# A change to a kernel

A Trainium2 kernel in raw Bass. Each change is traced through the code before it is run; then its result is given, and at the end why.

## The kernel

This version passes the check below. Parts that the changes do not touch are left out, as marked.

~~~python
from contextlib import ExitStack
import concourse.bass as bass
from concourse import mybir
ALU = mybir.AluOpType
ACT = mybir.ActivationFunctionType
AX = mybir.AxisListType
F32 = mybir.dt.float32
F16 = mybir.dt.float16
BF16 = mybir.dt.bfloat16
I32 = mybir.dt.int32
P = 128
def lm_tower_kernel(nc, ids, A_T, B_T, wqkv_T, qkv_b, wo_T, wo_b, ffn_q, ffn_s, out):
    NT = ids.shape[1]
    R, D = B_T.shape
    HD = wo_T.shape[0]
    H = 8
    E = HD // H
    KD = D // P
    NB = 4
    TB = NT // NB
    S = TB * P
    IT = ffn_q.shape[0]
    BI = 4
    NBLK = IT // BI
    HALF = D // 2
    EPS = 1e-5
    TERMS = 6
    KS = TERMS * E
    KX = KS + 3
    XS = 1024.0
    ctx = ExitStack()
    with ctx:
        def sb(name, shape, dt):
            return ctx.enter_context(nc.sbuf_tensor(name, shape, dt))
        def sem(name):
            return ctx.enter_context(nc.semaphore(name))
        hres = sb("hres", [P, NT, D], F32)
        xT = sb("xT", [P, NB, KD, 2, S], F16)
        wts = sb("wts", [P, BI, 3, 2, D], F16)
        zT = sb("zT", [P, BI, 2, S], F16)
        qst = sb("qst", [P, 2, HALF], I32)
        sst = sb("sst", [P, 2, HALF], F32)
        tnh = sb("tnh", [P, 2, S], F32)
        zf = sb("zf", [P, 2, S], F32)
# ... lines 45 to 63 left out
        smax = sb("smax", [P, 4], F32)
        sall = sb("sall", [P, 4], F32)
        sexp = sb("sexp", [P, 8], I32)
        spow = sb("spow", [P, 8], I32)
        late = wts[:, 2:4, :, :, :].rearrange("p a b c d -> p (a b c d)")
        qT = late[:, 0:4096].bitcast(BF16).rearrange("p (h s) -> p h s", h=H)
        kT = late[:, 4096:8192].bitcast(BF16).rearrange("p (h s) -> p h s", h=H)
        BT = late[:, 8192:10240].bitcast(F32)[0:R, :]
        bo = late[:, 10240:12288].bitcast(F32)
        zflat = zT[:, :, :, :].rearrange("p a b c -> p (a b c)")
        woT = zflat[:, 0:2048].bitcast(F32)
        xs = zflat[:, 2048:4096].bitcast(F32)
        stacks = tnh[:, :, :].rearrange("p a b -> p (a b)").bitcast(BF16)
        qstack = stacks[:, 0:H * KS].rearrange("p (h r e) -> p h r e", h=H, r=TERMS)
        kstack = stacks[:, H * KS:2 * H * KS].rearrange("p (h r e) -> p h r e", h=H, r=TERMS)
        zff = zf[:, :, :].rearrange("p a b -> p (a b)")
        Mqkv = zff[:, 0:3 * HD]
        vaug = zff[:, 3 * HD:3 * HD + TB * H * (E + 1)].rearrange("p (t h e) -> p t h e", t=TB, h=H)
# ... lines 82 to 91 left out
        s_ld = hres[0:IT, NT - 3:NT, :]
        banks = ctx.enter_context(nc.psum_tensor("banks", [P, 8, 512], F32))
        def bank(i, n=1):
            return banks[:, i, :] if n == 1 else banks[:, i:i + n, :]
        def bankb(i):
            return banks[:, i, :].bitcast(BF16)
# ... lines 98 to 103 left out
        sall_in = sem("sall_in")
        low_in = sem("low_in")
# ... lines 106 to 109 left out
        spow_step = sem("spow_step")
# ... lines 111 to 160 left out
        q_in = [sem("q_in0"), sem("q_in1")]
        s_in = [sem("s_in0"), sem("s_in1")]
        w_made = sem("w_made")
        whi_made = sem("whi_made")
        wlo_made = sem("wlo_made")
        gate_ps = sem("gate_ps")
        up_ps = sem("up_ps")
        tanh_made = sem("tanh_made")
        sg_made = sem("sg_made")
        zf_made = sem("zf_made")
        gu_free = sem("gu_free")
        zhi_made = sem("zhi_made")
        zlo_made = sem("zlo_made")
        down_ps = sem("down_ps")
        down_free = sem("down_free")
        out_done = sem("out_done")
        GU_UNITS = BI * 4
        DN_UNITS = BI * 2
        UNITS = GU_UNITS + DN_UNITS
        block = ctx.enter_context(nc.Block())
        def stand(eng):
            eng.sem_inc(waited, 1)
        @block.sync
        def _(sp):
            sp.dma_start(ids_sb[:, :], ids).then_inc(ids_in, 16)
            sp.dma_start(BT, B_T).then_inc(BT_in, 16)
            sp.dma_start(wqkv, wqkv_T.rearrange("(k p) n -> p k n", p=P)).then_inc(wqkv_in, 16)
            sp.dma_start(Mqkv[R:R + 1, :], qkv_b).then_inc(bias_in, 16)
            sp.dma_start(bo, wo_b.partition_broadcast(P)).then_inc(bo_in, 16)
            sp.dma_start(woT, wo_T).then_inc(wo_in, 16)
            sp.dma_start(s_ld, ffn_s).then_inc(sall_in, 16)
            def load_unit(it, m, half, u, slot):
                if u is not None:
                    sp.wait_ge(wlo_made, u)
                sp.dma_start(qst[:, slot, :], ffn_q[it, m, :, half * HALF:(half + 1) * HALF])\
                    .then_inc(q_in[slot], 16)
                sp.dma_start(sst[:, slot, :], ffn_s[it, m, half * HALF:(half + 1) * HALF]
                             .partition_broadcast(P)).then_inc(s_in[slot], 16)
            for n in range(GU_UNITS):
                load_unit(n // 4, n // 2 % 2, n % 2, n - 1 if n >= 2 else None, n % 2)
            with sp.Fori(0, NBLK - 1) as b:
                for n in range(DN_UNITS):
                    load_unit(b * BI + n // 2, 2, n % 2, b * UNITS + GU_UNITS + n - 1, n % 2)
                for n in range(GU_UNITS):
                    load_unit(b * BI + BI + n // 4, n // 2 % 2, n % 2, b * UNITS + UNITS + n - 1, n % 2)
            for n in range(DN_UNITS):
                load_unit((NBLK - 1) * BI + n // 2, 2, n % 2, (NBLK - 1) * UNITS + GU_UNITS + n - 1, n % 2)
            for t in range(NT):
                sp.wait_ge(down_free, 2 + (NBLK - 1) * NT + t + 1)
                sp.dma_start(out[t * P:(t + 1) * P, :], hres[:, t, :]).then_inc(out_done, 16)
            sp.wait_ge(out_done, 16 * NT)
        @block.gpsimd
        def _(pool):
# ... lines 214 to 250 left out
                    def kp(j):
                        return part[:, t % 2, j, HD:2 * HD].rearrange("p (h e) -> p h e", h=H)
# ... lines 253 to 257 left out
            def split_lo(base, it, m, half, n):
                u = base + n
                pool.wait_ge(whi_made, u + 1)
                dst = wts[:, it, m, :, half * HALF:(half + 1) * HALF]
                pool.tensor_tensor(dst[:, 1, :], sst[:, n % 2, :], dst[:, 0, :], ALU.subtract)\
                    .then_inc(wlo_made, 1)
            for n in range(GU_UNITS):
                split_lo(0, n // 4, n // 2 % 2, n % 2, n)
            with pool.Fori(0, NBLK - 1) as b:
                for n in range(DN_UNITS):
                    split_lo(b * UNITS + GU_UNITS, n // 2, 2, n % 2, n)
                for n in range(GU_UNITS):
                    split_lo(b * UNITS + UNITS, n // 4, n // 2 % 2, n % 2, n)
            for n in range(DN_UNITS):
                split_lo((NBLK - 1) * UNITS + GU_UNITS, n // 2, 2, n % 2, n)
        @block.scalar
        def _(act):
# ... lines 275 to 325 left out
            def split_hi(base, it, m, half, n):
                act.wait_ge(w_made, base + n + 1)
                act.activation(wts[:, it, m, 0, half * HALF:(half + 1) * HALF], sst[:, n % 2, :], ACT.Copy)\
                    .then_inc(whi_made, 1)
            def step(n, it):
                s = n * BI + it
                act.wait_ge(gate_ps, s + 1)
                act.activation(tnh[:, it % 2, :], bank(it % 2), ACT.Tanh,
                               scale=spow[:, 3:4].bitcast(F32)).then_inc(tanh_made, 1)
                act.wait_ge(zf_made, s + 1)
                act.activation(zT[:, it, 0, :], zf[:, it % 2, :], ACT.Copy).then_inc(zhi_made, 1)
            def one_block(b, is_last):
                for c in range(NB):
                    for it in range(BI):
                        step(b * NB + c, it)
                        if c == 0:
                            if it == 0:
                                act.wait_ge(down_ps, b * NT)
                            for k in range(2):
                                split_hi(b * UNITS + GU_UNITS, it, 2, k, 2 * it + k)
                        if c == NB - 1 and not is_last:
                            for k in range(4):
                                split_hi(b * UNITS + UNITS, it, k // 2, k % 2, 4 * it + k)
            for n in range(GU_UNITS):
                split_hi(0, n // 4, n // 2 % 2, n % 2, n)
            with act.Fori(0, NBLK - 1) as b:
                one_block(b, False)
            one_block(NBLK - 1, True)
        @block.vector
        def _(dve):
            dve.wait_ge(sall_in, 16)
            dve.memset(smax[:, :], 0.0).then_inc(smax_made, 1)
            dve.wait_ge(smax_made, 1)
            dve.tensor_reduce(smax[0:IT, 0:3], s_ld, AX.X, ALU.max, apply_absolute_value=True)\
# ... lines 360 to 372 left out
            dve.tensor_scalar(sexp[:, 4:7], sexp[:, 0:3], -1, 265, ALU.mult, ALU.add).then_inc(spow_step, 1)
            dve.tensor_scalar(sexp[:, 3:4], sexp[:, 0:1], -22, None, ALU.add).then_inc(spow_step, 1)
            dve.tensor_tensor(sexp[:, 7:8], sexp[:, 0:1], sexp[:, 1:2], ALU.add).then_inc(spow_step, 1)
            dve.wait_ge(spow_step, 5)
            dve.tensor_tensor(sexp[:, 7:8], sexp[:, 7:8], sexp[:, 2:3], ALU.add).then_inc(spow_step, 1)
            dve.wait_ge(spow_step, 6)
            dve.tensor_scalar(sexp[:, 7:8], sexp[:, 7:8], -252, 1, ALU.add, ALU.max).then_inc(spow_step, 1)
            dve.wait_ge(spow_step, 7)
            dve.tensor_scalar(sexp[:, 7:8], sexp[:, 7:8], 254, None, ALU.min).then_inc(spow_step, 1)
            dve.wait_ge(spow_step, 8)
            dve.tensor_single_scalar(spow[:, 3:8], sexp[:, 3:8], 23, ALU.logical_shift_left)\
# ... lines 384 to 386 left out
            with dve.Fori(0, NB) as b:
                STEPS = 5
# ... lines 389 to 416 left out
                    def qp(j):
                        return part[:, t % 2, j, 0:HD].rearrange("p (h e) -> p h e", h=H)
# ... lines 419 to 482 left out
            dve.sem_inc(gu_free, 2)
            dve.sem_inc(down_free, 2)
            def dequant(base, m, n):
                u = base + n
                dve.wait_ge(q_in[n % 2], (u // 2) * 16 + 16 if isinstance(u, int) else base * 8 + (n // 2) * 16 + 16)
                dve.wait_ge(s_in[n % 2], (u // 2) * 16 + 16 if isinstance(u, int) else base * 8 + (n // 2) * 16 + 16)
                dve.scalar_tensor_tensor(out=sst[:, n % 2, :], in0=qst[:, n % 2, :],
                                         scalar=spow[:, 4 + m:5 + m].bitcast(F32), in1=sst[:, n % 2, :],
                                         op0=ALU.mult, op1=ALU.mult).then_inc(w_made, 1)
            def step(n, it):
                s = n * BI + it
                dve.wait_ge(tanh_made, s + 1)
                dve.scalar_tensor_tensor(out=tnh[:, it % 2, :], in0=tnh[:, it % 2, :], scalar=1.0,
                                         in1=bank(it % 2), op0=ALU.add, op1=ALU.mult).then_inc(sg_made, 1)
                dve.wait_ge(up_ps, s + 1)
                dve.wait_ge(sg_made, s + 1)
                dve.scalar_tensor_tensor(out=zf[:, it % 2, :], in0=tnh[:, it % 2, :], scalar=2.0 ** -56,
                                         in1=bank(2 + it % 2), op0=ALU.mult, op1=ALU.mult)\
                    .then_inc(zf_made, 1)
                dve.wait_ge(zf_made, s + 1)
                dve.sem_inc(gu_free, 1)
                dve.wait_ge(zhi_made, s + 1)
                dve.tensor_tensor(zT[:, it, 1, :], zf[:, it % 2, :], zT[:, it, 0, :], ALU.subtract)\
                    .then_inc(zlo_made, 1)
            def one_block(b, is_last):
                for c in range(NB):
                    n = b * NB + c
                    for it in range(BI):
                        step(n, it)
                        if c == 0:
                            for k in range(2):
                                dequant(b * UNITS + GU_UNITS, 2, 2 * it + k)
                        if c == NB - 1 and not is_last:
                            for k in range(4):
                                dequant(b * UNITS + UNITS, k // 2, 4 * it + k)
                    for t in range(TB):
                        dve.wait_ge(down_ps, n * TB + t + 1)
                        hv = hres[:, c * TB + t, :].rearrange("p (a c) -> p a c", a=2)
                        dve.scalar_tensor_tensor(out=hv, in0=bank(4 + 2 * (t % 2), 2),
                                                 scalar=spow[:, 7:8].bitcast(F32), in1=hv,
                                                 op0=ALU.mult, op1=ALU.add).then_inc(down_free, 1)
            dve.wait_ge(spow_step, 9)
            for n in range(GU_UNITS):
                dequant(0, n // 2 % 2, n)
            with dve.Fori(0, NBLK - 1) as b:
                one_block(b, False)
            one_block(NBLK - 1, True)
        @block.tensor
        def _(pe):
# ... lines 532 to 605 left out
                def scores_t(h):
                    for j in range(2):
                        if h >= 1:
                            pe.wait_ge(probs_made, (b * H + h) * 2 + j - 1)
                        for k in range(2):
                            k0 = (2 * j + k) * P
                            i = pe.matmul(bank(2 * j + k), kT[0:KX, h, k0:k0 + P], qT[0:KX, h, :],
                                          start=True, stop=True)
                        i.then_inc(scoreT_ps, 1)
# ... lines 615 to 652 left out
            with pe.Fori(0, NBLK) as b:
                with pe.Fori(0, NB) as c:
                    n = b * NB + c
                    for it in range(BI):
                        s = n * BI + it
                        pe.wait_ge(wlo_made, b * UNITS + 4 * it + 4)
                        pe.wait_ge(gu_free, s + 1)
                        for m, done in ((0, gate_ps), (1, up_ps)):
                            ps = bank(2 * m + it % 2)
                            for k in range(KD):
                                w = wts[:, it, m, :, k * P:(k + 1) * P]
                                x = xT[:, c, k, :, :]
                                pe.matmul(ps, w[:, 0, :], x[:, 0, :], start=(k == 0), stop=False)
                                pe.matmul(ps, w[:, 0, :], x[:, 1, :], start=False, stop=False)
                                i = pe.matmul(ps, w[:, 1, :], x[:, 0, :], start=False, stop=(k == KD - 1))
                            i.then_inc(done, 1)
                    def down(t, k):
                        zz = zT[:, k, :, t * P:(t + 1) * P]
                        w = wts[:, k, 2, :, :]
                        for zp, wp in ((0, 0), (0, 1), (1, 0)):
                            for j in range(2):
                                i = pe.matmul(bank(4 + 2 * (t % 2) + j), zz[:, zp, :],
                                              w[:, wp, j * 512:(j + 1) * 512],
                                              start=(k == 0 and (zp, wp) == (0, 0)),
                                              stop=(k == BI - 1 and (zp, wp) == (1, 0)))
                        return i
                    pe.wait_ge(wlo_made, b * UNITS + UNITS)
                    pe.wait_ge(zlo_made, n * BI + BI - 1)
                    for t0 in range(0, TB, 2):
                        for t in (t0, t0 + 1):
                            pe.wait_ge(down_free, n * TB + t + 1)
                            for k in range(BI - 1):
                                down(t, k)
                        pe.wait_ge(zlo_made, n * BI + BI)
                        for t in (t0, t0 + 1):
                            down(t, BI - 1).then_inc(down_ps, 1)
def kernel(x, L0_tok_A, L0_tok_B, L0_attn_Wqk_w, L0_attn_Wqk_b, L0_attn_Wv_w, L0_attn_Wv_b, L0_attn_Wo_w,
           L0_attn_Wo_b, L0_ffn_gate_q, L0_ffn_gate_s, L0_ffn_up_q, L0_ffn_up_s, L0_ffn_down_q, L0_ffn_down_s):
    import numpy as np
    import concourse.bacc as bacc
    from concourse.bass_utils import run_bass_kernel_spmd
    def arr(a):
        return np.asarray(a)
    nb, seq = x.shape
    D = L0_tok_B.shape[0]
    HD = L0_attn_Wv_w.shape[0]
    wqk = arr(L0_attn_Wqk_w).reshape(HD, 2, D)
    bqk = arr(L0_attn_Wqk_b).reshape(HD, 2)
    wqkv = np.concatenate([wqk[:, 0], wqk[:, 1], arr(L0_attn_Wv_w)], 0).T
    bqkv = np.concatenate([bqk[:, 0], bqk[:, 1], arr(L0_attn_Wv_b)])[None, :]
    def up_tiles(w):
        i, d = w.shape
        return arr(w).reshape(i // P, P, d // P, P).transpose(0, 3, 2, 1).reshape(i // P, P, d)
    def up_scales(s):
        i, g = s.shape
        return arr(s).reshape(i // P, P, g).transpose(0, 2, 1).reshape(i // P, g * P)
    dq = arr(L0_ffn_down_q)
    q = np.stack([up_tiles(L0_ffn_gate_q), up_tiles(L0_ffn_up_q), dq.T.reshape(-1, P, D)], 1)
    s = np.stack([up_scales(L0_ffn_gate_s), up_scales(L0_ffn_up_s), arr(L0_ffn_down_s).T], 1)
    arrays = {
        "ids": arr(x).reshape(-1, P).T,
        "A_T": arr(L0_tok_A).T,
        "B_T": arr(L0_tok_B).T,
        "wqkv_T": wqkv,
        "qkv_b": bqkv,
        "wo_T": arr(L0_attn_Wo_w).T,
        "wo_b": arr(L0_attn_Wo_b),
        "ffn_q": q,
        "ffn_s": s,
    }
    arrays = {k: np.ascontiguousarray(v) for k, v in arrays.items()}
    nc = bacc.Bacc("TRN2", target_bir_lowering=False, num_devices=1)
    args = [nc.dram_tensor(k, v.shape, mybir.dt.from_np(v.dtype), kind="ExternalInput").ap()
            for k, v in arrays.items()]
    out = nc.dram_tensor("out", (nb * seq, D), F32, kind="ExternalOutput").ap()
    lm_tower_kernel(nc, *args, out)
    got = run_bass_kernel_spmd(nc, [arrays], core_ids=[0])
    return got.results[0]["out"].reshape(nb, seq, D)
~~~

## The check

Each version is built for the chip and then run in the instruction-level simulator with its race detector on. The run must end, and the outputs must be finite and agree with the reference within bounds. A version can fail by a data race, a semaphore race, a deadlock, NaN or inf, wrong values, a read of memory that it has not written, or a refusal by the build. The simulator fills memory that was never written with NaN and refuses most reads of bytes that still belong to an earlier tile. The race detector takes semaphore waits and drains, with what follows from them, as order. Queue order serves between TensorE's matmuls and transposes, except in the row-tile case below; on another engine it does not order a compute instruction's write after an earlier compute instruction's read, whatever the distance. It also counts as data races, when nothing orders them, two engines on one PSUM bank and 32-partition quadrant, reads included; two matmuls from different row tiles of one tiling mode into one bank and quadrant; and two Pool instructions in which different Q7 cores both read or both write the same 16 partitions, the cores being counted from each operand's start partition. A wait on an engine's compute instruction covers its earlier compute instructions. Most reads of SBUF or PSUM bytes last written under another tensor's name are refused, padding included.

## Change 1, to the kernel above

~~~diff
--- before.py
+++ after.py
@@ -9,7 +9,7 @@
 BF16 = mybir.dt.bfloat16
 I32 = mybir.dt.int32
 P = 128
-def lm_tower_kernel(nc, ids, A_T, B_T, wqkv_T, qkv_b, wo_T, wo_b, ffn_q, ffn_s, out):
+def lm_tower_kernel(nc, ids, A_T, B_T, wqkv_T, qkv_b, wo_T, wo_b, gu_q, gu_s, dn_q, dn_s, out):
     NT = ids.shape[1]
     R, D = B_T.shape
     HD = wo_T.shape[0]
@@ -19,8 +19,8 @@
     NB = 4
     TB = NT // NB
     S = TB * P
-    IT = ffn_q.shape[0]
-    BI = 4
+    IT = gu_q.shape[0]
+    BI = 2
     NBLK = IT // BI
     HALF = D // 2
     EPS = 1e-5
@@ -36,12 +36,16 @@
             return ctx.enter_context(nc.semaphore(name))
         hres = sb("hres", [P, NT, D], F32)
         xT = sb("xT", [P, NB, KD, 2, S], F16)
-        wts = sb("wts", [P, BI, 3, 2, D], F16)
-        zT = sb("zT", [P, BI, 2, S], F16)
+        wgu = sb("wgu", [P, 2, BI, 2, D], F16)
+        wdn = sb("wdn", [P, 2, BI, 2, D], F16)
+        zT = sb("zT", [P, 2, BI, 2, S], F16)
+        gsc = sb("gsc", [P, 2, BI, 2, KD], F32)
         qst = sb("qst", [P, 2, HALF], I32)
         sst = sb("sst", [P, 2, HALF], F32)
-        tnh = sb("tnh", [P, 2, S], F32)
-        zf = sb("zf", [P, 2, S], F32)
+        accd = sb("accd", [P, BI, 2, S], F32)
+        acca = sb("acca", [P, BI, 2, S], F32)
+        tmpa = sb("tmpa", [P, 2, S], F32)
+        tnh = sb("tnh", [P, S], F32)
         identf = sb("identf", [P, P], F32)
         identb = sb("identb", [P, P], BF16)
         ids_sb = sb("ids_sb", [P, NT], I32)
@@ -65,20 +69,23 @@
         sall = sb("sall", [P, 4], F32)
         sexp = sb("sexp", [P, 8], I32)
         spow = sb("spow", [P, 8], I32)
-        late = wts[:, 2:4, :, :, :].rearrange("p a b c d -> p (a b c d)")
-        qT = late[:, 0:4096].bitcast(BF16).rearrange("p (h s) -> p h s", h=H)
-        kT = late[:, 4096:8192].bitcast(BF16).rearrange("p (h s) -> p h s", h=H)
-        BT = late[:, 8192:10240].bitcast(F32)[0:R, :]
-        bo = late[:, 10240:12288].bitcast(F32)
-        zflat = zT[:, :, :, :].rearrange("p a b c -> p (a b c)")
-        woT = zflat[:, 0:2048].bitcast(F32)
-        xs = zflat[:, 2048:4096].bitcast(F32)
-        stacks = tnh[:, :, :].rearrange("p a b -> p (a b)").bitcast(BF16)
+        qT = wgu[:, 1, :, :, :].rearrange("p a b c -> p (a b c)").bitcast(BF16)\
+            .rearrange("p (h s) -> p h s", h=H)
+        kT = wdn[:, 1, :, :, :].rearrange("p a b c -> p (a b c)").bitcast(BF16)\
+            .rearrange("p (h s) -> p h s", h=H)
+        zflat = zT[:, :, :, :, :].rearrange("p q a b c -> p (q a b c)").bitcast(F32)
+        woT = zflat[:, 0:D]
+        xs = zflat[:, D:2 * D]
+        accf = accd[:, :, :, :].rearrange("p a b c -> p (a b c)")
+        BT = accf[0:R, 0:D]
+        bo = accf[:, D:2 * D]
+        accg = acca[:, :, :, :].rearrange("p a b c -> p (a b c)")
+        stacks = accg[:, 0:H * KS].bitcast(BF16)
         qstack = stacks[:, 0:H * KS].rearrange("p (h r e) -> p h r e", h=H, r=TERMS)
         kstack = stacks[:, H * KS:2 * H * KS].rearrange("p (h r e) -> p h r e", h=H, r=TERMS)
-        zff = zf[:, :, :].rearrange("p a b -> p (a b)")
-        Mqkv = zff[:, 0:3 * HD]
-        vaug = zff[:, 3 * HD:3 * HD + TB * H * (E + 1)].rearrange("p (t h e) -> p t h e", t=TB, h=H)
+        Mqkv = accg[:, 1024:1024 + 3 * HD]
+        vaug = tmpa[:, :, :].rearrange("p a b -> p (a b)")[:, 0:TB * H * (E + 1)]\
+            .rearrange("p (t h e) -> p t h e", t=TB, h=H)
         last = xT[:, NB - 1, :, :, :].rearrange("p a b c -> p (a b c)").bitcast(F32)
         probs = last.rearrange("p (n k s) -> p n k s", n=2, k=TB)
         wqkv = last[:, 0:KD * 3 * HD].rearrange("p (k n) -> p k n", k=KD)
@@ -89,7 +96,8 @@
         o_sb = last[:, 2304:2304 + TB * HD].rearrange("p (t c) -> p t c", t=TB)
         oT = last[:, 2816:2816 + S]
         BcT = last[0:R, 3072:4096]
-        s_ld = hres[0:IT, NT - 3:NT, :]
+        gs_ld = hres[:, NT - 3, 0:NBLK * BI * 2 * KD]
+        ds_ld = hres[0:IT, NT - 2, :]
         banks = ctx.enter_context(nc.psum_tensor("banks", [P, 8, 512], F32))
         def bank(i, n=1):
             return banks[:, i, :] if n == 1 else banks[:, i:i + n, :]
@@ -102,6 +110,7 @@
         wo_in = sem("wo_in")
         bo_in = sem("bo_in")
         sall_in = sem("sall_in")
+        gsc_in = [sem("gsc_in0"), sem("gsc_in1")]
         low_in = sem("low_in")
         ident_step = sem("ident_step")
         ones_set = sem("ones_set")
@@ -163,20 +172,63 @@
         w_made = sem("w_made")
         whi_made = sem("whi_made")
         wlo_made = sem("wlo_made")
-        gate_ps = sem("gate_ps")
-        up_ps = sem("up_ps")
+        gu_cast = sem("gu_cast")
+        group_ps = sem("group_ps")
+        act_evac = sem("act_evac")
+        dve_evac = sem("dve_evac")
+        pool_added = sem("pool_added")
+        merged = sem("merged")
         tanh_made = sem("tanh_made")
         sg_made = sem("sg_made")
         zf_made = sem("zf_made")
-        gu_free = sem("gu_free")
         zhi_made = sem("zhi_made")
         zlo_made = sem("zlo_made")
         down_ps = sem("down_ps")
-        down_free = sem("down_free")
+        down_added = sem("down_added")
         out_done = sem("out_done")
-        GU_UNITS = BI * 4
+        OWNER = "DADDADDADDADADAD"
+        ND, NA = OWNER.count("D"), OWNER.count("A")
+        GROUPS = []
+        for p_, o_ in enumerate(OWNER):
+            i_ = OWNER[:p_].count(o_)
+            GROUPS.append((o_, i_, i_ % 2, i_ // 2 + (0 if o_ == "D" else ND // 2)))
+        RING = 4
+        LAG = BI + 1
+        PER_BLK = NB * BI
+        BODY = 2 * PER_BLK
+        SLOTS = NBLK * PER_BLK
+        TURNS = SLOTS // BODY - 1
+        GU_UNITS = BI * 2 * 2
         DN_UNITS = BI * 2
         UNITS = GU_UNITS + DN_UNITS
+        def evac_wait(eng, s, p):
+            o, i, _, _ = GROUPS[p]
+            eng.wait_ge(dve_evac if o == "D" else act_evac, s * (ND if o == "D" else NA) + i + 1)
+        def schedule(eng, slot):
+            for s in range(LAG):
+                slot(s, s, s // PER_BLK)
+            with eng.Fori(0, TURNS) as i:
+                for r in range(LAG, LAG + BODY):
+                    slot(i * BODY + r, r, i * 2 + r // PER_BLK)
+            for s in range(TURNS * BODY + LAG, SLOTS + LAG + 1):
+                slot(s, s, s // PER_BLK)
+        def gsc_loads(s, r, B):
+            if isinstance(s, int):
+                return 16 * (B // 2 + 1)
+            return (s - r) // BODY * 16 + 16 * (r // BODY + 1)
+        def has_groups(r):
+            return r < SLOTS
+        def has_z(r):
+            return 1 <= r <= SLOTS
+        def prefetch(r):
+            q = r % PER_BLK
+            if r >= SLOTS - PER_BLK:
+                return [], []
+            return ([2 * q, 2 * q + 1], []) if 2 * q < GU_UNITS else ([], [q - GU_UNITS // 2])
+        def gu_unit(par, k):
+            return wgu[:, par, k // 4, k // 2 % 2, (k % 2) * HALF:(k % 2 + 1) * HALF]
+        def dn_unit(par, d):
+            return wdn[:, par, d // 2, :, (d % 2) * HALF:(d % 2 + 1) * HALF]
         block = ctx.enter_context(nc.Block())
         def stand(eng):
             eng.sem_inc(waited, 1)
@@ -188,25 +240,50 @@
             sp.dma_start(Mqkv[R:R + 1, :], qkv_b).then_inc(bias_in, 16)
             sp.dma_start(bo, wo_b.partition_broadcast(P)).then_inc(bo_in, 16)
             sp.dma_start(woT, wo_T).then_inc(wo_in, 16)
-            sp.dma_start(s_ld, ffn_s).then_inc(sall_in, 16)
-            def load_unit(it, m, half, u, slot):
-                if u is not None:
-                    sp.wait_ge(wlo_made, u)
-                sp.dma_start(qst[:, slot, :], ffn_q[it, m, :, half * HALF:(half + 1) * HALF])\
-                    .then_inc(q_in[slot], 16)
-                sp.dma_start(sst[:, slot, :], ffn_s[it, m, half * HALF:(half + 1) * HALF]
-                             .partition_broadcast(P)).then_inc(s_in[slot], 16)
-            for n in range(GU_UNITS):
-                load_unit(n // 4, n // 2 % 2, n % 2, n - 1 if n >= 2 else None, n % 2)
-            with sp.Fori(0, NBLK - 1) as b:
-                for n in range(DN_UNITS):
-                    load_unit(b * BI + n // 2, 2, n % 2, b * UNITS + GU_UNITS + n - 1, n % 2)
-                for n in range(GU_UNITS):
-                    load_unit(b * BI + BI + n // 4, n // 2 % 2, n % 2, b * UNITS + UNITS + n - 1, n % 2)
-            for n in range(DN_UNITS):
-                load_unit((NBLK - 1) * BI + n // 2, 2, n % 2, (NBLK - 1) * UNITS + GU_UNITS + n - 1, n % 2)
+            sp.dma_start(gs_ld.rearrange("p (b c) -> p b c", b=NBLK), gu_s.rearrange("b p c -> p b c"))\
+                .then_inc(sall_in, 16)
+            sp.dma_start(ds_ld, dn_s).then_inc(sall_in, 16)
+            def load_block(B):
+                first = isinstance(B, int)
+                for k in range(UNITS):
+                    if not first or k >= 2:
+                        if 2 <= k < 2 + GU_UNITS:
+                            sp.wait_ge(gu_cast, B * GU_UNITS + k - 1)
+                            stand(sp)
+                        else:
+                            sp.wait_ge(w_made, B * DN_UNITS + k - 1 - (GU_UNITS if k >= 2 else 0))
+                            stand(sp)
+                    if k < GU_UNITS:
+                        src = gu_q[B * BI + k // 4, k // 2 % 2]
+                    else:
+                        d = k - GU_UNITS
+                        src = dn_q[B * BI + d // 2]
+                    sp.dma_start(qst[:, k % 2, :], src[:, (k % 2) * HALF:(k % 2 + 1) * HALF])\
+                        .then_inc(q_in[k % 2], 16)
+                    if k >= GU_UNITS:
+                        if not first or d >= 2:
+                            sp.wait_ge(wlo_made, B * DN_UNITS + d - 1)
+                            stand(sp)
+                        sp.dma_start(sst[:, d % 2, :], dn_s[B * BI + d // 2, (d % 2) * HALF:(d % 2 + 1) * HALF]
+                                     .partition_broadcast(P)).then_inc(s_in[d % 2], 16)
+            def load_scales(B, par):
+                sp.dma_start(gsc[:, par, :, :, :].rearrange("p a b c -> p (a b c)"), gu_s[B])\
+                    .then_inc(gsc_in[par], 16)
+            load_scales(0, 0)
+            load_scales(1, 1)
+            load_block(0)
+            with sp.Fori(0, NBLK // 2 - 1) as i:
+                for par in range(2):
+                    load_block(i * 2 + 1 + par)
+                    sp.wait_ge(dve_evac, (i * 2 + par + 1) * (PER_BLK * ND))
+                    stand(sp)
+                    sp.wait_ge(act_evac, (i * 2 + par + 1) * (PER_BLK * NA))
+                    stand(sp)
+                    load_scales(i * 2 + par + 2, par)
+            with sp.Fori(NBLK - 1, NBLK) as i:
+                load_block(i)
             for t in range(NT):
-                sp.wait_ge(down_free, 2 + (NBLK - 1) * NT + t + 1)
+                sp.wait_ge(down_added, 2 + (NBLK - 1) * NT + t + 1)
                 sp.dma_start(out[t * P:(t + 1) * P, :], hres[:, t, :]).then_inc(out_done, 16)
             sp.wait_ge(out_done, 16 * NT)
         @block.gpsimd
@@ -255,21 +332,40 @@
                     pool.tensor_copy(kstack[:, :, 2, :], kp(2)).then_inc(kstack_made, 1)
                 pool.wait_ge(var2_made, b + 1)
                 pool.tensor_tensor(rs2[:, :], rs2[:, :], mhalf[:, :], ALU.pow).then_inc(rstd2_made, 1)
-            def split_lo(base, it, m, half, n):
-                u = base + n
-                pool.wait_ge(whi_made, u + 1)
-                dst = wts[:, it, m, :, half * HALF:(half + 1) * HALF]
-                pool.tensor_tensor(dst[:, 1, :], sst[:, n % 2, :], dst[:, 0, :], ALU.subtract)\
+            def split_lo(B, par, d):
+                pool.wait_ge(whi_made, B * DN_UNITS + d + 1)
+                w = dn_unit(par, d)
+                pool.tensor_tensor(w[:, 1, :], sst[:, d % 2, :], w[:, 0, :], ALU.subtract)\
                     .then_inc(wlo_made, 1)
-            for n in range(GU_UNITS):
-                split_lo(0, n // 4, n // 2 % 2, n % 2, n)
-            with pool.Fori(0, NBLK - 1) as b:
-                for n in range(DN_UNITS):
-                    split_lo(b * UNITS + GU_UNITS, n // 2, 2, n % 2, n)
-                for n in range(GU_UNITS):
-                    split_lo(b * UNITS + UNITS, n // 4, n // 2 % 2, n % 2, n)
-            for n in range(DN_UNITS):
-                split_lo((NBLK - 1) * UNITS + GU_UNITS, n // 2, 2, n % 2, n)
+            def slot(s, r, B):
+                it, pit, pz = r % BI, (r - 1) % BI, (r - 1) // BI % 2
+                def add(i):
+                    m = i % 2
+                    pool.wait_ge(act_evac, s * NA + i + 1)
+                    if i >= 4:
+                        pool.wait_ge(pool_added, s * (NA - 2) + i - 3)
+                    pool.tensor_tensor(acca[:, it, m, :], acca[:, it, m, :], tmpa[:, m, :], ALU.add)\
+                        .then_inc(pool_added, 1)
+                if has_z(r):
+                    for m in range(2):
+                        pool.wait_ge(dve_evac, (s - 1) * ND + ND - 1 + m)
+                        pool.wait_ge(pool_added, (s - 1) * (NA - 2) + NA - 3 + m)
+                        pool.tensor_tensor(accd[:, pit, m, :], accd[:, pit, m, :], acca[:, pit, m, :],
+                                           ALU.add).then_inc(merged, 1)
+                if has_groups(r):
+                    for i in range(2, NA - 1):
+                        add(i)
+                if has_z(r):
+                    pool.wait_ge(zhi_made, s)
+                    pool.tensor_tensor(zT[:, pz, pit, 1, :], accd[:, pit, 1, :], zT[:, pz, pit, 0, :],
+                                       ALU.subtract).then_inc(zlo_made, 1)
+                if has_groups(r):
+                    add(NA - 1)
+                for d in prefetch(r)[1]:
+                    split_lo(B + 1, (r // PER_BLK + 1) % 2, d)
+            for d in range(DN_UNITS):
+                split_lo(0, 0, d)
+            schedule(pool, slot)
         @block.scalar
         def _(act):
             act.wait_ge(BcT_ps, 1)
@@ -323,40 +419,67 @@
                         act.activation(xT[:, b, 4 * j:4 * j + 4, 0, t * P:(t + 1) * P],
                                        bank(j).rearrange("p (k s) -> p k s", k=4), ACT.Copy)\
                             .then_inc(xhi_made, 1)
-            def split_hi(base, it, m, half, n):
-                act.wait_ge(w_made, base + n + 1)
-                act.activation(wts[:, it, m, 0, half * HALF:(half + 1) * HALF], sst[:, n % 2, :], ACT.Copy)\
-                    .then_inc(whi_made, 1)
-            def step(n, it):
-                s = n * BI + it
-                act.wait_ge(gate_ps, s + 1)
-                act.activation(tnh[:, it % 2, :], bank(it % 2), ACT.Tanh,
-                               scale=spow[:, 3:4].bitcast(F32)).then_inc(tanh_made, 1)
-                act.wait_ge(zf_made, s + 1)
-                act.activation(zT[:, it, 0, :], zf[:, it % 2, :], ACT.Copy).then_inc(zhi_made, 1)
-            def one_block(b, is_last):
-                for c in range(NB):
-                    for it in range(BI):
-                        step(b * NB + c, it)
-                        if c == 0:
-                            if it == 0:
-                                act.wait_ge(down_ps, b * NT)
-                            for k in range(2):
-                                split_hi(b * UNITS + GU_UNITS, it, 2, k, 2 * it + k)
-                        if c == NB - 1 and not is_last:
-                            for k in range(4):
-                                split_hi(b * UNITS + UNITS, it, k // 2, k % 2, 4 * it + k)
-            for n in range(GU_UNITS):
-                split_hi(0, n // 4, n // 2 % 2, n % 2, n)
-            with act.Fori(0, NBLK - 1) as b:
-                one_block(b, False)
-            one_block(NBLK - 1, True)
+            def cast_gu(B, par, k):
+                act.wait_ge(q_in[k % 2], B * (8 * UNITS) + (k // 2 + 1) * 16)
+                act.activation(gu_unit(par, k), qst[:, k % 2, :], ACT.Copy).then_inc(gu_cast, 1)
+            def split_hi(B, par, d):
+                act.wait_ge(w_made, B * DN_UNITS + d + 1)
+                act.activation(dn_unit(par, d)[:, 0, :], sst[:, d % 2, :], ACT.Copy).then_inc(whi_made, 1)
+            def slot(s, r, B):
+                it, pit, pz, par = r % BI, (r - 1) % BI, (r - 1) // BI % 2, r // PER_BLK % 2
+                for p, (o, i, m, k) in enumerate(GROUPS):
+                    if o == "D" or not has_groups(r):
+                        continue
+                    if i == 0 and r % PER_BLK == 0:
+                        act.wait_ge(gsc_in[par], gsc_loads(s, r, B))
+                    act.wait_ge(group_ps, s * (ND + NA) + p + 1)
+                    if i < 2:
+                        dst = acca[:, it, m, :]
+                        if r >= BI:
+                            act.wait_ge(merged, s * 2 - 3 + m)
+                    else:
+                        dst = tmpa[:, m, :]
+                        if r >= 1 or i >= 4:
+                            act.wait_ge(pool_added, s * (NA - 2) + i - 3)
+                    act.activation(dst, bank(p % RING), ACT.Copy, scale=gsc[:, par, it, m, k:k + 1])\
+                        .then_inc(act_evac, 1)
+                    if i == 2:
+                        tanh(s, r)
+                    if i == 4:
+                        z_hi(s, r)
+                if not has_groups(r):
+                    tanh(s, r)
+                    z_hi(s, r)
+                for k in prefetch(r)[0]:
+                    cast_gu(B + 1, 1 - par, k)
+                for d in prefetch(r)[1]:
+                    split_hi(B + 1, 1 - par, d)
+            def tanh(s, r):
+                if has_z(r):
+                    act.wait_ge(merged, s * 2 - 1)
+                    if r >= 2:
+                        act.wait_ge(zf_made, s - 1)
+                    act.activation(tnh[:, :], accd[:, (r - 1) % BI, 0, :], ACT.Tanh, scale=0.5 / XS)\
+                        .then_inc(tanh_made, 1)
+            def z_hi(s, r):
+                if has_z(r):
+                    act.wait_ge(zf_made, s)
+                    act.activation(zT[:, (r - 1) // BI % 2, (r - 1) % BI, 0, :], accd[:, (r - 1) % BI, 1, :],
+                                   ACT.Copy).then_inc(zhi_made, 1)
+            for k in range(GU_UNITS):
+                cast_gu(0, 0, k)
+            for d in range(DN_UNITS):
+                split_hi(0, 0, d)
+            schedule(act, slot)
         @block.vector
         def _(dve):
-            dve.wait_ge(sall_in, 16)
+            dve.wait_ge(sall_in, 32)
             dve.memset(smax[:, :], 0.0).then_inc(smax_made, 1)
             dve.wait_ge(smax_made, 1)
-            dve.tensor_reduce(smax[0:IT, 0:3], s_ld, AX.X, ALU.max, apply_absolute_value=True)\
+            gs_v = gs_ld.rearrange("p (t m k) -> p m t k", t=IT, m=2)
+            for m in range(2):
+                dve.tensor_reduce(smax[:, m:m + 1], gs_v[:, m], AX.XY, ALU.max, apply_absolute_value=True)
+            dve.tensor_reduce(smax[0:IT, 2:3], ds_ld, AX.X, ALU.max, apply_absolute_value=True)\
                 .then_inc(smax_made, 1)
             dve.wait_ge(BT_in, 16)
             dve.tensor_reduce(bmean[:, :], BT, AX.X, ALU.add).then_inc(Bc_step, 1)
@@ -370,17 +493,18 @@
             dve.wait_ge(spow_step, 1)
             dve.tensor_scalar(sexp[:, 0:3], sexp[:, 0:3], 64, None, ALU.max).then_inc(spow_step, 1)
             dve.wait_ge(spow_step, 2)
-            dve.tensor_scalar(sexp[:, 4:7], sexp[:, 0:3], -1, 265, ALU.mult, ALU.add).then_inc(spow_step, 1)
-            dve.tensor_scalar(sexp[:, 3:4], sexp[:, 0:1], -22, None, ALU.add).then_inc(spow_step, 1)
-            dve.tensor_tensor(sexp[:, 7:8], sexp[:, 0:1], sexp[:, 1:2], ALU.add).then_inc(spow_step, 1)
-            dve.wait_ge(spow_step, 5)
-            dve.tensor_tensor(sexp[:, 7:8], sexp[:, 7:8], sexp[:, 2:3], ALU.add).then_inc(spow_step, 1)
+            dve.tensor_scalar(sexp[:, 4:5], sexp[:, 2:3], -1, 265, ALU.mult, ALU.add).then_inc(spow_step, 1)
+            dve.tensor_tensor(sexp[:, 6:7], sexp[:, 0:1], sexp[:, 1:2], ALU.add).then_inc(spow_step, 1)
+            dve.wait_ge(spow_step, 4)
+            dve.tensor_tensor(sexp[:, 7:8], sexp[:, 6:7], sexp[:, 2:3], ALU.add).then_inc(spow_step, 1)
+            dve.tensor_scalar(sexp[:, 5:6], sexp[:, 6:7], -1, 347, ALU.mult, ALU.add).then_inc(spow_step, 1)
             dve.wait_ge(spow_step, 6)
             dve.tensor_scalar(sexp[:, 7:8], sexp[:, 7:8], -252, 1, ALU.add, ALU.max).then_inc(spow_step, 1)
-            dve.wait_ge(spow_step, 7)
+            dve.tensor_scalar(sexp[:, 5:6], sexp[:, 5:6], 1, 254, ALU.max, ALU.min).then_inc(spow_step, 1)
+            dve.wait_ge(spow_step, 8)
             dve.tensor_scalar(sexp[:, 7:8], sexp[:, 7:8], 254, None, ALU.min).then_inc(spow_step, 1)
-            dve.wait_ge(spow_step, 8)
-            dve.tensor_single_scalar(spow[:, 3:8], sexp[:, 3:8], 23, ALU.logical_shift_left)\
+            dve.wait_ge(spow_step, 9)
+            dve.tensor_single_scalar(spow[:, 4:8], sexp[:, 4:8], 23, ALU.logical_shift_left)\
                 .then_inc(spow_step, 1)
             dve.memset(kT[KS:KX, :, :], 1.0).then_inc(ones_set, 1)
             dve.wait_ge(low_in, 16 * NT)
@@ -480,53 +604,70 @@
                         xd = xT[:, b, 4 * j:4 * j + 4, :, t * P:(t + 1) * P]
                         dve.tensor_tensor(xd[:, :, 1, :], bank(j).rearrange("p (k s) -> p k s", k=4),
                                           xd[:, :, 0, :], ALU.subtract).then_inc(xlo_made, 1)
-            dve.sem_inc(gu_free, 2)
-            dve.sem_inc(down_free, 2)
-            def dequant(base, m, n):
-                u = base + n
-                dve.wait_ge(q_in[n % 2], (u // 2) * 16 + 16 if isinstance(u, int) else base * 8 + (n // 2) * 16 + 16)
-                dve.wait_ge(s_in[n % 2], (u // 2) * 16 + 16 if isinstance(u, int) else base * 8 + (n // 2) * 16 + 16)
-                dve.scalar_tensor_tensor(out=sst[:, n % 2, :], in0=qst[:, n % 2, :],
-                                         scalar=spow[:, 4 + m:5 + m].bitcast(F32), in1=sst[:, n % 2, :],
+            dve.sem_inc(down_added, 2)
+            def dequant(B, par, d):
+                dve.wait_ge(q_in[d % 2], B * (8 * UNITS) + 8 * GU_UNITS + (d // 2 + 1) * 16)
+                dve.wait_ge(s_in[d % 2], B * (8 * DN_UNITS) + (d // 2 + 1) * 16)
+                dve.scalar_tensor_tensor(out=sst[:, d % 2, :], in0=qst[:, d % 2, :],
+                                         scalar=spow[:, 4:5].bitcast(F32), in1=sst[:, d % 2, :],
                                          op0=ALU.mult, op1=ALU.mult).then_inc(w_made, 1)
-            def step(n, it):
-                s = n * BI + it
-                dve.wait_ge(tanh_made, s + 1)
-                dve.scalar_tensor_tensor(out=tnh[:, it % 2, :], in0=tnh[:, it % 2, :], scalar=1.0,
-                                         in1=bank(it % 2), op0=ALU.add, op1=ALU.mult).then_inc(sg_made, 1)
-                dve.wait_ge(up_ps, s + 1)
-                dve.wait_ge(sg_made, s + 1)
-                dve.scalar_tensor_tensor(out=zf[:, it % 2, :], in0=tnh[:, it % 2, :], scalar=2.0 ** -56,
-                                         in1=bank(2 + it % 2), op0=ALU.mult, op1=ALU.mult)\
-                    .then_inc(zf_made, 1)
-                dve.wait_ge(zf_made, s + 1)
-                dve.sem_inc(gu_free, 1)
-                dve.wait_ge(zhi_made, s + 1)
-                dve.tensor_tensor(zT[:, it, 1, :], zf[:, it % 2, :], zT[:, it, 0, :], ALU.subtract)\
-                    .then_inc(zlo_made, 1)
-            def one_block(b, is_last):
-                for c in range(NB):
-                    n = b * NB + c
-                    for it in range(BI):
-                        step(n, it)
-                        if c == 0:
-                            for k in range(2):
-                                dequant(b * UNITS + GU_UNITS, 2, 2 * it + k)
-                        if c == NB - 1 and not is_last:
-                            for k in range(4):
-                                dequant(b * UNITS + UNITS, k // 2, 4 * it + k)
-                    for t in range(TB):
-                        dve.wait_ge(down_ps, n * TB + t + 1)
-                        hv = hres[:, c * TB + t, :].rearrange("p (a c) -> p a c", a=2)
-                        dve.scalar_tensor_tensor(out=hv, in0=bank(4 + 2 * (t % 2), 2),
-                                                 scalar=spow[:, 7:8].bitcast(F32), in1=hv,
-                                                 op0=ALU.mult, op1=ALU.add).then_inc(down_free, 1)
-            dve.wait_ge(spow_step, 9)
-            for n in range(GU_UNITS):
-                dequant(0, n // 2 % 2, n)
-            with dve.Fori(0, NBLK - 1) as b:
-                one_block(b, False)
-            one_block(NBLK - 1, True)
+            def down_add(count, r):
+                t = (r - LAG) // BI % NB * TB + (r - LAG) % BI * 2
+                hv = hres[:, t + 1 if count[1] else t, :].rearrange("p (a c) -> p a c", a=2)
+                dve.wait_ge(down_ps, count[0])
+                dve.scalar_tensor_tensor(out=hv, in0=bank(4 + 2 * count[1], 2), scalar=spow[:, 7:8].bitcast(F32),
+                                         in1=hv, op0=ALU.mult, op1=ALU.add).then_inc(down_added, 1)
+            def slot(s, r, B):
+                it, pit, par = r % BI, (r - 1) % BI, r // PER_BLK % 2
+                def second_tile():
+                    if LAG + 1 <= r <= SLOTS + LAG:
+                        down_add(((s - LAG) * 2, 1), r - 1)
+                def first_tile():
+                    if LAG <= r < SLOTS + LAG:
+                        down_add(((s - LAG) * 2 + 1, 0), r)
+                def z():
+                    if has_z(r):
+                        dve.wait_ge(tanh_made, s)
+                        dve.scalar_tensor_tensor(out=tnh[:, :], in0=tnh[:, :], scalar=1.0,
+                                                 in1=accd[:, pit, 0, :], op0=ALU.add, op1=ALU.mult)\
+                            .then_inc(sg_made, 1)
+                        dve.wait_ge(sg_made, s)
+                        dve.wait_ge(merged, s * 2)
+                        dve.scalar_tensor_tensor(out=accd[:, pit, 1, :], in0=tnh[:, :],
+                                                 scalar=spow[:, 5:6].bitcast(F32), in1=accd[:, pit, 1, :],
+                                                 op0=ALU.mult, op1=ALU.mult).then_inc(zf_made, 1)
+                if not has_groups(r):
+                    second_tile()
+                    z()
+                    first_tile()
+                    return
+                for p, (o, i, m, k) in enumerate(GROUPS):
+                    if o == "A":
+                        continue
+                    if i == 0 and r % PER_BLK == 0:
+                        dve.wait_ge(gsc_in[par], gsc_loads(s, r, B))
+                    acc, sc = accd[:, it, m, :], gsc[:, par, it, m, k:k + 1]
+                    dve.wait_ge(group_ps, s * (ND + NA) + p + 1)
+                    if i < 2:
+                        if r >= BI:
+                            dve.wait_ge(zlo_made, s - 1)
+                        dve.tensor_scalar(acc, bank(p % RING), sc, None, ALU.mult).then_inc(dve_evac, 1)
+                    else:
+                        dve.wait_ge(dve_evac, s * ND + i - 1)
+                        dve.scalar_tensor_tensor(out=acc, in0=bank(p % RING), scalar=sc, in1=acc,
+                                                 op0=ALU.mult, op1=ALU.add).then_inc(dve_evac, 1)
+                    if i == 1:
+                        second_tile()
+                    if i == 5:
+                        z()
+                    if i == 7:
+                        first_tile()
+                for d in prefetch(r)[1]:
+                    dequant(B + 1, 1 - par, d)
+            dve.wait_ge(spow_step, 10)
+            for d in range(DN_UNITS):
+                dequant(0, 0, d)
+            schedule(dve, slot)
         @block.tensor
         def _(pe):
             pe.wait_ge(ident_step, 4)
@@ -650,42 +791,46 @@
                                              xs[:, (4 * j + k) * P:(4 * j + k + 1) * P], identf[:, :])
                         i.then_inc(xsT_ps, 1)
             pe.wait_ge(xlo_made, NT * 2)
-            with pe.Fori(0, NBLK) as b:
-                with pe.Fori(0, NB) as c:
-                    n = b * NB + c
-                    for it in range(BI):
-                        s = n * BI + it
-                        pe.wait_ge(wlo_made, b * UNITS + 4 * it + 4)
-                        pe.wait_ge(gu_free, s + 1)
-                        for m, done in ((0, gate_ps), (1, up_ps)):
-                            ps = bank(2 * m + it % 2)
-                            for k in range(KD):
-                                w = wts[:, it, m, :, k * P:(k + 1) * P]
-                                x = xT[:, c, k, :, :]
-                                pe.matmul(ps, w[:, 0, :], x[:, 0, :], start=(k == 0), stop=False)
-                                pe.matmul(ps, w[:, 0, :], x[:, 1, :], start=False, stop=False)
-                                i = pe.matmul(ps, w[:, 1, :], x[:, 0, :], start=False, stop=(k == KD - 1))
-                            i.then_inc(done, 1)
-                    def down(t, k):
-                        zz = zT[:, k, :, t * P:(t + 1) * P]
-                        w = wts[:, k, 2, :, :]
-                        for zp, wp in ((0, 0), (0, 1), (1, 0)):
-                            for j in range(2):
-                                i = pe.matmul(bank(4 + 2 * (t % 2) + j), zz[:, zp, :],
-                                              w[:, wp, j * 512:(j + 1) * 512],
-                                              start=(k == 0 and (zp, wp) == (0, 0)),
-                                              stop=(k == BI - 1 and (zp, wp) == (1, 0)))
-                        return i
-                    pe.wait_ge(wlo_made, b * UNITS + UNITS)
-                    pe.wait_ge(zlo_made, n * BI + BI - 1)
-                    for t0 in range(0, TB, 2):
-                        for t in (t0, t0 + 1):
-                            pe.wait_ge(down_free, n * TB + t + 1)
-                            for k in range(BI - 1):
-                                down(t, k)
-                        pe.wait_ge(zlo_made, n * BI + BI)
-                        for t in (t0, t0 + 1):
-                            down(t, BI - 1).then_inc(down_ps, 1)
+            def slot(s, r, B):
+                it, c, par = r % BI, r // BI % NB, r // PER_BLK % 2
+                downs = []
+                if LAG <= r < SLOTS + LAG:
+                    dr = r - LAG
+                    zpar, dpar, t0 = dr // BI % 2, dr // PER_BLK % 2, dr % BI * 2
+                    downs = [(t, k, zp, wp, j) for t in range(2) for k in range(BI)
+                             for zp, wp in ((0, 0), (0, 1), (1, 0)) for j in range(2)]
+                    if dr % PER_BLK == 0:
+                        pe.wait_ge(wlo_made, B * DN_UNITS + DN_UNITS)
+                    if dr % BI == 0:
+                        pe.wait_ge(zlo_made, s - 1)
+                half = len(downs) // 2
+                def down(x):
+                    t, k, zp, wp, j = downs[x]
+                    if x % half == 0:
+                        pe.wait_ge(down_added, (s - LAG) * 2 + t + 1)
+                    i = pe.matmul(bank(4 + 2 * t + j), zT[:, zpar, k, zp, (t0 + t) * P:(t0 + t + 1) * P],
+                                  wdn[:, dpar, k, wp, j * 512:(j + 1) * 512],
+                                  start=(k == 0 and (zp, wp) == (0, 0)),
+                                  stop=(k == BI - 1 and (zp, wp) == (1, 0)))
+                    if x % half == half - 1:
+                        i.then_inc(down_ps, 1)
+                for p, (o, _, m, k) in enumerate(GROUPS):
+                    n = len(GROUPS)
+                    for x in range(len(downs) * p // n, len(downs) * (p + 1) // n):
+                        down(x)
+                    if not has_groups(r):
+                        continue
+                    if p == 0 and r % PER_BLK < BI:
+                        pe.wait_ge(gu_cast, B * GU_UNITS + (it + 1) * 4)
+                    if p >= RING:
+                        evac_wait(pe, s, p - RING)
+                    elif r >= 1:
+                        evac_wait(pe, s - 1, n + p - RING)
+                    w = wgu[:, par, it, m, k * P:(k + 1) * P]
+                    pe.matmul(bank(p % RING), w, xT[:, c, k, 0, :], start=True, stop=False)
+                    pe.matmul(bank(p % RING), w, xT[:, c, k, 1, :], start=False, stop=True)\
+                        .then_inc(group_ps, 1)
+            schedule(pe, slot)
 def kernel(x, L0_tok_A, L0_tok_B, L0_attn_Wqk_w, L0_attn_Wqk_b, L0_attn_Wv_w, L0_attn_Wv_b, L0_attn_Wo_w,
            L0_attn_Wo_b, L0_ffn_gate_q, L0_ffn_gate_s, L0_ffn_up_q, L0_ffn_up_s, L0_ffn_down_q, L0_ffn_down_s):
     import numpy as np
@@ -705,10 +850,8 @@
         return arr(w).reshape(i // P, P, d // P, P).transpose(0, 3, 2, 1).reshape(i // P, P, d)
     def up_scales(s):
         i, g = s.shape
-        return arr(s).reshape(i // P, P, g).transpose(0, 2, 1).reshape(i // P, g * P)
-    dq = arr(L0_ffn_down_q)
-    q = np.stack([up_tiles(L0_ffn_gate_q), up_tiles(L0_ffn_up_q), dq.T.reshape(-1, P, D)], 1)
-    s = np.stack([up_scales(L0_ffn_gate_s), up_scales(L0_ffn_up_s), arr(L0_ffn_down_s).T], 1)
+        return arr(s).reshape(i // (2 * P), 2, P, g).transpose(0, 2, 1, 3)
+    gu_s = np.stack([up_scales(L0_ffn_gate_s), up_scales(L0_ffn_up_s)], 3)
     arrays = {
         "ids": arr(x).reshape(-1, P).T,
         "A_T": arr(L0_tok_A).T,
@@ -717,8 +860,10 @@
         "qkv_b": bqkv,
         "wo_T": arr(L0_attn_Wo_w).T,
         "wo_b": arr(L0_attn_Wo_b),
-        "ffn_q": q,
-        "ffn_s": s,
+        "gu_q": np.stack([up_tiles(L0_ffn_gate_q), up_tiles(L0_ffn_up_q)], 1),
+        "gu_s": gu_s.reshape(gu_s.shape[0], P, -1),
+        "dn_q": arr(L0_ffn_down_q).T.reshape(-1, P, D),
+        "dn_s": arr(L0_ffn_down_s).T,
     }
     arrays = {k: np.ascontiguousarray(v) for k, v in arrays.items()}
     nc = bacc.Bacc("TRN2", target_bir_lowering=False, num_devices=1)
~~~

### Trace

1. Hunks in order.
- Arguments split into `gu_q, gu_s, dn_q, dn_s`; `BI` 4 to 2.
- Buffers `wgu`, `wdn`, `gsc`, `accd`, `acca`, `tmpa`, smaller `tnh`; aliases qT, kT, woT, xs, BT, bo, stacks, Mqkv and vaug moved; `gs_ld`, `ds_ld` replace `s_ld`.
- New semaphores, `GROUPS`, `LAG`, `schedule`, predicates.
- SP: `load_block`, `load_scales`; Pool, ACT, DVE, PE: a `slot` body each; DVE exponent chain renumbered.
- Host: scales packed as [block, P, it, m, k].

2. Sizes. `bank` has 512 columns, so S = 512, TB = 4, NB = 4, NT = 16; D = 1024, KD = 8. Old buffers: 49152 + 8192 + 4096 + 4096 = 65536 bytes. New: 16384 + 16384 + 8192 + 256 + 8192 + 8192 + 4096 + 2048 = 63744. Space shrinks.

3. Do the aliases fit, and are they dead before reuse? `wgu[:, 1]` has 4096 halves = 8 heads x 512. `zflat` is 2048 floats, holding woT and xs. vaug needs 4 x 8 x 17 = 544 of 1024 floats if HD = 128. ACT, DVE and Pool overwrite these regions only behind `group_ps`, and PE issues groups only after `pe.wait_ge(xlo_made, NT * 2)`, the end of attention. Some attention readers are left out; nothing printed contradicts this.

4. Scale statistics. Two DMAs raise `sall_in` to 32 and DVE waits 32. `smax_made` still totals 2, and the last reduce's increment covers the two before it on the engine. `gs_ld` is laid out (b, it, m, k), which `"p (t m k) -> p m t k"` reads correctly.

5. Exponents. `spow_step`: 2, then 3 and 4; wait 4; 5 and 6; wait 6; 7 and 8; wait 8; 9; wait 9; 10. The final wait is 10, so it matches. Scaling: gate and up each carry 2^10, tanh uses 0.5/1024. z is 2·silu·up·2^20·2^(347−e0−e1−127) = silu·up·2^(241−e0−e1), as before, so `spow[:,7:8]` still cancels it.

6. GROUPS. D sits at p = 0,2,3,5,6,8,9,11,13,15 (ND = 10); A at 1,4,7,10,12,14 (NA = 6). D covers k = 0..4 and A k = 5..7 for both m, all 8 columns. The ring of 4 banks is released by `evac_wait(pe, s, p - RING)`.

7. SP staging. For k = 2..9 the wait is `gu_cast >= B*8 + k - 1`, the cast of unit k−2. For k = 0 of a later block it is `w_made >= 4B − 1`, the dequant of down unit 2, which used the same slot. k = 10 waits `4B + 1`. These free the right slot.

8. Weight reuse. Down units of B+1 are written at q = 4..7 of block B, while block B−1's last down is in slot 8B+2. DVE's adds wait on its `down_ps` before the dequant, and ACT's split waits for that. Closed.

9. `schedule`. LAG = 3, BODY = 16, SLOTS = 8·NBLK, TURNS = NBLK/2 − 1. Static slots are 0,1,2; each loop trip traces r = 3..18 with s = 16i + r; the tail runs to SLOTS + 3. Python predicates see r, once for all trips, so each predicate must give the same answer for r and for 16i + r. `has_z` and `r >= BI` are true throughout the body. `LAG <= r` is true too.

10. What of DVE's `if LAG + 1 <= r <= SLOTS + LAG` in `second_tile`? At r = 3 it reads 4 <= 3, false. On trip 0 that is right, since s = 3 has no earlier second tile. On trip 1, s = 19, and the second tile of down step dr = 15 (produced by PE in slot 18) is due. It is not emitted on any trip at r = 3, and `down_add(..., r - 1)` appears nowhere else for that step.

11. Does a count suffer? `down_added` starts at 2. Before slot 19, DVE has done first tiles for dr = 0..15 (16) and second tiles for dr = 0..14 (15), so the value is 33. In slot 19 PE has downs for dr = 16: 24 matmuls, half = 12. For x = 0 it waits `(19-3)*2 + 0 + 1` = 33, met. For x = 12 it waits 34. That x falls at p = 8, since 24·8//16 = 12.

12. Can DVE bring 34 in time? Its only add in slot 19 is `first_tile()` at `i == 7`, which is p = 11. Before it DVE must pass `group_ps >= s*16 + p + 1` for p = 8, 9 and 11. PE is blocked before issuing group 8, as `down(x)` comes first in that iteration. DVE waits at p = 8 for group 8; PE waits for `down_added` 34. No other engine increments either semaphore. In a correct slot, such as 18, `second_tile()` at `i == 1` (p = 2) supplies the missing increment, hence no stop there.

13. Is trip 1 reached? It needs TURNS >= 2, thus NBLK >= 6, IT >= 12, a hidden width of at least 1536. IT is not printed; with D = 1024 a width of 2048 or more is expected, so this is near certain. With IT = 8 there is one trip; slot 19 is then in the static tail with r = 19 and the test holds.

14. Does any earlier fault preempt it? Slots 0..18: `gsc_in` counts are 16 for block 0, 16 for block 1 and 32 at r = 16. SP reloads only after `dve_evac` 80 and `act_evac` 48. accd reuse waits `zlo_made >= s - 1`; acca reuse waits `merged`; tmpa reuse waits `pool_added`. GpSimd operands are all SBUF. No fault appears.

15. Forecast: the front end and first loop trip proceed, then PE and DVE block on each other in slot 19 because the r-based predicate drops a due second-tile add. It is certain on every schedule once the loop makes two trips. The remaining doubt is the unprinted IT.

Verdict before the run: it deadlocks (chance of passing: 6 in 100).

### Result

The version deadlocked.

~~~text
DeadlockException: Deadlock detected!
simulate(): machine quiescent with 8 timeline(s) still parked — deadlock:
  Core 0: DVE waits for PE, PE waits for DVE.
  The program has branches, so an instruction said to be still to come may never run.
  Core 0: DVE is stuck at I-4124 (RegisterAlu, just before kernel.py:657): group_ps (Sem173) is 312 and must be >= 313. PE I-6790 (Matmult, kernel.py:831) adds 1 on each pass of its loop, and PE is stuck in that loop at I-6848; 463 more instructions would add to it.
  Core 0: PE is stuck at I-6848 (Matmult, kernel.py:811): down_added (Sem184) is 33 and must be >= 34. DVE I-4153 (TensorScalarPtr, kernel.py:618) adds 1 on each pass of its loop, and DVE is stuck in that loop at I-4124; 63 more instructions would add to it.
  Core 0: PL is stuck at I-765 (TensorTensor, kernel.py:347): act_evac (Sem174) is 117 and must be >= 118. ACT I-2176 (Activation, kernel.py:444) adds 1 on each pass of its loop, and ACT is stuck in that loop at I-2203; 173 more instructions would add to it.
  Core 0: ACT is stuck at I-2203 (EventSemaphore, just before kernel.py:444): group_ps (Sem173) is 312 and must be >= 315. PE I-6790 (Matmult, kernel.py:831) adds 1 on each pass of its loop, and PE is stuck in that loop at I-6848; 463 more instructions would add to it.
  Core 0: SP is stuck at I-192 (EventSemaphore, just before kernel.py:261): gu_cast (Sem172) is 30 and must be >= 31. ACT I-2230 (Activation, kernel.py:424) adds
~~~

## Trying a fix

Steps 10 to 12 hold: group_ps 312 against 313 is DVE at p = 8 of slot 19, down_added 33 against 34 is PE's x = 12. Peeling one more slot in `schedule` gives every r-based predicate one answer on all trips; no other printed predicate slips.

~~~diff
--- before.py
+++ after.py
@@ -206,10 +206,10 @@
             eng.wait_ge(dve_evac if o == "D" else act_evac, s * (ND if o == "D" else NA) + i + 1)
         def schedule(eng, slot):
-            for s in range(LAG):
+            for s in range(LAG + 1):
                 slot(s, s, s // PER_BLK)
             with eng.Fori(0, TURNS) as i:
-                for r in range(LAG, LAG + BODY):
+                for r in range(LAG + 1, LAG + 1 + BODY):
                     slot(i * BODY + r, r, i * 2 + r // PER_BLK)
-            for s in range(TURNS * BODY + LAG, SLOTS + LAG + 1):
+            for s in range(TURNS * BODY + LAG + 1, SLOTS + LAG + 1):
                 slot(s, s, s // PER_BLK)
         def gsc_loads(s, r, B):
~~~

Static slots become 0 to 3 and the loop covers r = 4 to 19, so slot 19 reaches `second_tile` through r = 19 and PE gets its 34. At r = 19 the block index is i * 2 + 2, which the down-weight wait needs. Every slot still runs once, and parities repeat over 16 slots. Later trips, the tail and the output values remain untested, but their printed counts agree; left-out lines and numerical bounds leave a small doubt. Chance of passing: 88 in 100.

The patched version failed with a data race.

~~~text
RaceCondition: Single-core race (core 0)
WRITE(qst) without proper synchronization with prior op READ(qst) which is DVE instruction #1769, but this WRITE is only synchronized with DVE instructions through #1768. The current op is SDMA packets on HWDGE queue of SP (qSPDynamicHW) engines 0,1,2,3,4,5,6,7,8,9,10,11,12,13,14,15 (#231 on engine 0).
Prior Instruction I-5204 : DVE TensorScalarPtr wait:S[s_in1]>=R[DVE_tmp_5113] out=[dt.float32@sst_set+512:[[1024, 128], [1, 512]]] in=[dt.int32@qst_set+512:[[1024, 128], [1, 512]], dt.float32@spow_set+4:[[8, 128], [1, 1]], dt.float32@sst_set+512:[[1024, 128], [1, 512]]] op0=AluOpType.mult reverse0=False op1=AluOpType.mult reverse1=False apply_transpose=False is_tensor_scalar_addr=False is_scalar_tensor_tensor=True is_tensor_tensor_scan=False negate_second_output=False  update:S[w_made]++1
[cut]
~~~

### A second try, on top of the first

The first fault is gone: slot 19 is past, and a fault it hid shows. I-5204 is the `dequant` of an odd unit on qst slot 1; #1768 fits the last `dve_evac` before it, which SP waits for ahead of a later block. The `w_made` wait owed at k = 1, 4B, would cover #1769, so it seems absent. Only `first` drops it, and `first` is true of any Python int. By the printed DMA count, #231 fits k = 1 of the block under `sp.Fori(NBLK - 1, NBLK)`; likely that one-trip loop hands out a plain int, so block NBLK - 1 passes for block 0. At k = 0 the `dve_evac` wait happens to cover the read. The sst loads for d = 0 and 1 lose their `wlo_made` wait likewise. `first` must mean block 0 alone. The message's end is cut.

~~~diff
--- before.py
+++ after.py
@@ -245,5 +245,5 @@
             sp.dma_start(ds_ld, dn_s).then_inc(sall_in, 16)
             def load_block(B):
-                first = isinstance(B, int)
+                first = isinstance(B, int) and B == 0
                 for k in range(UNITS):
                     if not first or k >= 2:
~~~

Block NBLK - 1 regains `w_made` waits of 4B - 1 and 4B and the two `wlo_made` waits, all on units of the block before, so they can be met and cannot deadlock. Block 0 keeps its exemption. Register-valued blocks trace as before, so if the one-trip loop gives a register, the race stays; that is the main doubt. The static tail and the final values have not yet been reached. Chance of passing: 86 in 100.

The patched version passed the check.

The pass confirms both causes: the last patch changes nothing unless `sp.Fori(NBLK - 1, NBLK)` hands `load_block` a plain int. It cures the race, adding no order beyond what other blocks have and giving up no part of the change. The first try's "no other printed predicate slips" is false: `first` did. It passed only together with the first patch, and was not run on a chip.

## Why change 1 failed

A Python `if` is fixed at trace time, by the code's own `schedule`; one traced body must suit every trip of its loop. Before the change, each block finished its down adds inside itself, so no add lagged into a later trip.

The second rule concerns `first`: being a Python int does not mean being block 0, since a loop of one trip can hand out its index as an int. The old `load_unit` had its missing wait named by `None`, for n < 2 at the start alone.

A chip would hang on the first fault too: by the Trainium skill, page "Debugging Trainium Hangs", unsatisfiable semaphore waits are a cause of kernel hangs.

The trace in hindsight. Right outcome by the right cause. Steps 10 to 12 decided it, and they hold.

Step 7 missed the second fault. The wait that it gives for k = 0 of a later block, and the like one in the code for k = 1, are right as written, but `first` removed them from the last block, so its claim that the right slot is freed fails there at k = 1. The deadlock hid this, since SP never reached that block.

Recounted: 63744 bytes, D at ten positions and A at six, a factor of 2^(241−e0−e1) in z, 24*8//16 = 12, last down of block B−1 in slot 8B + 2.

Step 13 was a guess about the unprinted IT. The stop in slot 19 inside the loops settles that a second trip ran. Step 3 leaned on left-out attention lines and on HD = 128; the patched version keeps those aliases, so the simulator accepts them. Step 14's finding of no earlier fault agrees with the stop in slot 19.

To carry over. When a software pipeline is rolled into a hardware loop whose body is traced once with a Python index, check that each Python predicate on that index gives the same answer for r and for trip * BODY + r on every trip, or that a differing answer does no harm; look at the body's first r against the longest lag used, and at the last trip against the end of the work. That an index is a Python int does not by itself mark the first block; test its value as well.
